# A change to a kernel

A Trainium2 kernel in raw Bass. Each change is traced through the code before it is run; then its result is given, and at the end why.

## The inputs

From the reference program:

~~~python
kernel_name = 'mk_seq_preln_d2_jaxref_r8_92dc67'
~~~

The reference program's inputs, by name, type and shape:

~~~text
L0_attn_x: float32 [8, 512, 128]
L0_attn_wq: float32 [128, 128]
L0_attn_wk: float32 [32, 128]
L0_attn_wv: float32 [32, 128]
L0_attn_wo: float32 [128, 128]
L0_ffn_router_w: float32 [128, 8]
L0_ffn_router_b: float32 [8]
L0_ffn_w1: float32 [8, 128, 1024]
L0_ffn_w2: float32 [8, 512, 128]
L1_attn_W_q: float32 [128, 128]
L1_attn_W_dkv: float32 [128, 32]
L1_attn_W_uk: float32 [32, 128]
L1_attn_W_uv: float32 [32, 128]
L1_attn_W_o: float32 [128, 128]
L1_attn_ln_gamma: float32 [32]
L1_attn_ln_beta: float32 [32]
L1_ffn_gate_w: float32 [8, 128]
L1_ffn_gate_b: float32 [8]
L1_ffn_w1: float32 [8, 128, 512]
L1_ffn_b1: float32 [8, 512]
L1_ffn_w2: float32 [8, 512, 128]
L1_ffn_b2: float32 [8, 128]
~~~

## The kernel

This version passes the check below. Parts that the changes do not touch are left out, as marked.

~~~python
import concourse.bass as bass
from concourse import mybir
from contextlib import ExitStack
from dataclasses import dataclass, field
F32 = mybir.dt.float32
BF16 = mybir.dt.bfloat16
I32 = mybir.dt.int32
ALU = mybir.AluOpType
ACT = mybir.ActivationFunctionType
AX = mybir.AxisListType.X
P = 128
BATCHES, SEQ, DIM = 8, 512, 128
QT = SEQ // P
TILES = BATCHES * QT
HEADS, HD = 16, 8
HALF_HEADS = HEADS // 2
KV0 = 4
LATENT = 32
EXPERTS = 8
FFN = 512
FCH = FFN // P
HALVES = 2
GB = BATCHES // HALVES
GT = GB * QT
TOPK = (1, 2)
SLOTS = tuple(GT * k + EXPERTS - 1 for k in TOPK)
MAXSLOTS = max(SLOTS)
EPS = 1e-5
SCALE = float(HD) ** -0.5
NEG = -3.0e38
VW = HD + 1
CW = 32
VROW = HEADS * VW + CW - VW
GROUPS = 6
RUNS_OF_Q = ((0, 3, 0, 0), (3, 2, 1, 0), (5, 1, 2, 0))
RUNS_OF_K = ((0, 3, 0, 1), (3, 2, 0, 1), (5, 1, 0, 0))
PAIRS = HEADS // 2
HALF_PAIRS = PAIRS // 2
ROWS = GROUPS * HD
MAXROWS = ROWS + 3
STACKS = 2
UNITS = (((0, 0, 0),), ((1, 0, 0),),
         ((0, 1, 0), (0, 3, 384)), ((1, 1, 0), (1, 3, 384)),
         ((0, 2, 0), (1, 2, 256)))
MASKS = {1: (2, SEQ, (0,)), 3: (2, SEQ, (0, 384)), 4: (1, 256, (0,))}
MASKS_A_QUAD = 4
C_ID, C_FIRST, C_ONE, C_RANK, C_THR, C_SLOT, C_HALF = 0, 128, 256, 264, 272, 288, 328
C_ALL = 332
M_UP, M_LOW, M_MASK_UP, M_MASK_LOW, M_TRI, MASK_COLS = 0, 128, 256, 384, 448, 576
PAIR_OF_ONES = 1.0 + 0x3F80 / 2.0 ** 23
BEHIND = 2
EXPD = 10
MAX_UNITS = sum(-(-HALF_PAIRS // (QT // (t + 1))) for t in range(QT))
FILL_SLOTS = 8
FILLS = (10.0, 11.0, 12.0, 13.0, 85.0, 95.0, 105.0, 115.0, 125.0, 135.0)
FIRST_PREP, FIRST_SCORES = 8.0, 76.0
AHEAD = (72.0, 82.0)
LAG = 3.0
LENGTHS = (36.0,) * 4 + (44.0,) * 8 + (38.0,) * 4
GAP = 0.0
HURRY = ((30.0, 30.0), (0.0, 30.0))
SCATTER = ((1.8, 1.2), (1.4, 1.0))
EXPERTS_AFTER = ((6.0, 6.0), (40.0, 6.0))
SLOT = ((2.6,2.6),(4.2,2.4))
COMBINE = ((1.6, 2.0), (2.0, 1.0))
W1_COLS = (2 * FFN, FFN + FCH + DIM)
W1_RING = (4, 6)
OUT_GROUP = 2
W1_AHEAD = 10.0
DMA = 16
@dataclass
class Use:
# ... lines 73 to 89 left out
def heads_a_bank(t):
    return SEQ // ((t + 1) * P)
class Timetable:
    def __init__(self):
        self.steps = []
    def put(self, at, kind, layer=0, b=0, x=None, y=None):
        self.steps.append(Step(kind, layer, b, x, y, at))
    def prep(self, layer, b, at, free):
        def put(after, *step):
            self.put(at + after, step[0], layer, b, *step[1:])
# ... lines 100 to 131 left out
    def maxima(self, layer, b, f, at, each):
        for t in range(QT):
            for p0 in range(0, HALF_PAIRS, heads_a_bank(t)):
                self.put(at, "max", layer, b, f, (t, p0))
                at += each
        at += 2.2
        for kind, after in (("m_hi", 0.0), ("m_mid", 1.8), ("m_park", 3.0), ("m_load", 5.2)):
            self.put(at + after, kind, layer, b, f)
        return at + 9.0
    def core(self, layer, b, at, each):
        for quad in range(4):
            for u in range(len(UNITS)):
                self.put(at, "score", layer, b, quad, u)
                at += each
            self.put(at + LAG - 1.5, "values", layer, b, quad, 0)
            self.put(at + LAG, "values", layer, b, quad, 1)
            self.put(at + LAG + 3.4, "normalise", layer, b, quad)
        at += LAG + 3.4
        self.put(at + 2.6, "turn_ctx", layer, b)
        self.put(at + 4.4, "project", layer, b)
        return at + 7.0
# ... lines 153 to 165 left out
    def scatter(self, layer, g, x, at, each):
        for t in range(QT * x, QT * x + QT):
            for k in range(TOPK[layer]):
                self.put(at, "scatter", layer, g, x, (t, k))
                at += each
        return at
    def combine(self, layer, g, x, at, each):
        for t in range(QT * x, QT * x + QT):
            for k in range(TOPK[layer]):
                self.put(at, "combine", layer, g, x, (t, k))
                at += each
        if layer == 1:
            self.put(at, "store", layer, g, x)
        return at
# ... lines 180 to 192 left out
def schedule():
    table = Timetable()
    table.put(21.5, "set_ones", x=1)
    table.put(40.0, "load_rest")
    for n, at in enumerate(FILLS):
        table.put(at, "fill", x=n)
    starts, end = [], 0.0
    for n, length in enumerate(LENGTHS):
        layer, b = n // BATCHES, n % BATCHES
        at = starts[-1] + LENGTHS[n - 1] + (GAP if n == BATCHES else 0.0) if n else FIRST_SCORES
        starts.append(at)
        if n < 2:
            table.prep(0, b, FIRST_PREP + 5.0 * b, (0.0, 0.0))
        else:
            old = starts[n - 2]
            table.prep(layer, b, at - AHEAD[layer], (old + LENGTHS[n - 2] / 2 + 2.0, old + LENGTHS[n - 2] + 2.0))
        if n == 0:
            table.maxima(layer, b, 0, at - 28.0, 1.3)
            table.maxima(layer, b, 1, at - 12.0, 1.5)
        else:
            each = min(length, LENGTHS[n - 1]) / 2 / MAX_UNITS
            table.maxima(layer, b, 0, at - MAX_UNITS * each - 11.0, each)
            table.maxima(layer, b, 1, at - 11.0, each)
        done = table.core(layer, b, at, length / 4 / len(UNITS))
        if layer == 0:
            for e in range(2):
                table.put(at + 2.0 + 16.0 * e, "load_expert", b // GB, 2 * (b % GB) + e)
        chosen = table.after(layer, b, done)
        if b % GB == GB - 1:
            g = b // GB
            for x in range(GB):
                chosen = table.scatter(layer, g, x, chosen, SCATTER[layer][g])
            end = table.experts(layer, g, max(chosen + EXPERTS_AFTER[layer][g], end + 12.0), SLOT[layer][g])
            at = end + 9.0
            for x in range(GB):
                at = table.combine(layer, g, x, at, COMBINE[layer][g])
    return sorted(table.steps, key=lambda s: s.at)
PARTS = {
    "set_ones": (("dve", 3.4),), "load_rest": (("sp", 10.0),), "fill": (("sp", 0.6),), "load_expert": (("sp", 0.5),),
    "stats": (("dve", 1.6), ("pool", 1.1)), "norm": (("pool", 1.7),), "turn": (("pe", 0.55), ("act", 0.52)),
    "q0": (("pe", 0.9), ("act", 0.52), ("dve", 0.62)), "kv0": (("pe", 1.1), ("act", 0.45), ("dve", 0.22)),
    "lat": (("pe", 0.8), ("act", 0.2)), "lat_turn": (("pe", 0.6), ("act", 0.52)), "v1": (("pe", 1.2), ("act", 0.52)),
    "rotate": (("pe", 0.95), ("dve", 0.62)), "sum": (("pool", 1.3),), "hi": (("act", 0.55), ("dve", 0.75)),
# ... lines 236 to 243 left out
    "second": (("pe", 0.9), ("dve", 0.24), ("sp", 0.5)), "combine": (("pool", 1.0), ("dve", 0.35)), "store": (("sp", 0.5),)}
PARTS_L1 = {"first": (("pe", 0.9), ("act", 1.2)), "choose": (("dve", 6.8),), "places": (("pe", 0.2), ("dve", 6.4))}
PARTS_MAX = ((("pe", 0.55), ("dve", 1.15)), (("pe", 0.38), ("dve", 1.15)), (("pe", 0.25), ("dve", 0.88)), (("pe", 0.3), ("dve", 1.15)))
LANDS = {"load_rest": 8.0, "fill": 5.0, "load_expert": 5.0, "park": 2.8, "stacks": 4.6, "m_park": 1.8, "m_load": 2.0, "scatter": 2.4,
         "fetch_w1": 4.6, "fetch": 3.0, "second": 2.4, "combine": 2.5}
RING_OF = {kind: "misc" for kind in ("turn", "q0", "kv0", "lat", "rotate", "lat_turn", "v1", "m_hi", "normalise", "values", "turn_ctx",
                                     "project", "logits", "places", "turn_rows", "second")}
RING_OF.update({kind: "pairs" for kind in ("max", "score", "first")})
RINGS = {"misc": (6, 7), "pairs": (0, 2, 4)}
NOT_BEFORE = ("set_ones", "load_rest", "fill", "load_expert")
XT_KINDS = ("turn", "turn_ctx")
HAND_OVER = 0.2
TURNED = 0.5
LATE = float("inf")
class Plan:
# ... lines 259 to 271 left out
    def parts(self, s):
        parts = (PARTS_L1 if s.layer else PARTS).get(s.kind) or PARTS[s.kind]
        if s.kind == "max":
            return PARTS_MAX[s.y[0]]
        if s.kind == "values":
            return (("pe", 1.45), *parts[1:]) if s.y else (("pe", 0.95),)
        if s.kind == "score":
            return tuple((e, us * len(MASKS[s.y][2]) if e == "pool" else us) for e, us in parts if e != "pool" or s.y in MASKS)
# ... lines 280 to 284 left out
    def rings_by_number(self):
        turn_of = {}
        for s in self.steps:
            name, size = {"score": ("expd", EXPD), "fetch": ("fetch", 2), "turn_rows": ("turn_rows", 2), "first": ("first", 2),
                          "second": ("out", 3), "fetch_w1": (f"w1{s.layer}", W1_RING[s.layer]), "combine": ("gathered", 4)
                          }.get(s.kind, (None, 1))
            if name and (s.kind != "second" or s.x % OUT_GROUP == 0):
                k = turn_of.get(name, 0)
                s.slot, s.turn = k % size, k // size
                turn_of[name] = k + 1
    def before(self, s, n):
        return self.by_kind[s.kind][s.n - n] if s.n >= n else None
    def users_of_xt(self, s):
        if s.kind == "turn_ctx":
            return [self.of("project", s.layer, s.b)]
        if s.x == "half":
            return [self.of("logits", s.layer, s.b)]
        if s.layer == 0:
            return [self.of("q0", 0, s.b), self.of("kv0", 0, s.b)]
        return [self.of("lat", 1, s.b), self.of("rotate", 1, s.b, "q", 1)]
    def needs(self, s, engine):
        of, layer, b, x, y = self.of, s.layer, s.b, s.x, s.y
        n = layer * BATCHES + b
        def at(kind, k, *rest):
            return (self.of(kind, k // BATCHES, k % BATCHES, *rest),) if k >= 0 else ()
        def done(engine, *steps):
            return [(step, engine) for step in steps if step]
        if s.kind == "stats" and engine == "dve":
# ... lines 313 to 315 left out
                return done("dve", of("project", layer, b))
            if layer:
                return done("dve", of("combine", 0, b // GB, b % GB, (QT * (b % GB) + QT - 1, 0)))
            return done("sp", of("load_rest")) if b > 1 else []
        if s.kind == "norm":
            out = done("pool", of("stats", layer, b, x))
            if x == "xn":
                out += done("pe", *at("turn", n - 1, "xn"))
            elif x == "half":
# ... lines 325 to 327 left out
                    out += done("pool", of("scatter", *last, k, (QT * k + QT - 1, TOPK[last[0]] - 1)))
            return out
        if s.kind == "turn" and engine == "pe":
            return done("pool", of("norm", layer, b, x))
        if s.kind in ("q0", "kv0"):
            if engine == "pe":
                return done("act", of("turn", 0, b, "xn"))
# ... lines 335 to 337 left out
                return out + (done("pe", *at("values", n - 3, 3, 1)) if part == "k" else [])
            return []
        if s.kind in ("lat", "rotate") and x != "k" and engine == "pe":
            return done("act", of("turn", 1, b, "xn"))
        if s.kind == "lat":
            return done("pe", of("lat_turn", 1, b - 1)) if b else []
        if s.kind == "lat_turn":
# ... lines 345 to 398 left out
            return done("act", of("turn_ctx", layer, b))
        if s.kind == "logits":
            if engine == "pe":
                return done("act", of("turn", layer, b, "half")) + (done("sp", of("load_rest")) if n == 0 else [])
            return self.route_before(s)
        if s.kind == "route" and engine == "dve":
            out = done("dve", *(of("logits", layer, GB * b + k) for k in range(GB)), self.before(of("places", layer, b), 1))
# ... lines 406 to 408 left out
        if s.kind == "places" and engine == "pe":
            return done("dve", of("choose", layer, b))
        if s.kind == "scatter":
            return done("dve", of("places", layer, b)) + done("pool", of("norm", layer, GB * b + x, "half")) + done("sp", of("fill", x=len(FILLS) - 1)) + (
                done("sp", of("fetch", 0, b, (SLOTS[0] - 1) // 4)) if layer else [])
        if s.kind == "fetch_w1":
            out = done("dve", of("places", layer, b))
# ... lines 416 to 455 left out
    def of_maximum(self, s, kind):
        return self.by_kind[kind][s.n - 1] if s.n else None
    def route_before(self, s):
        k = 2 * s.layer + s.b // GB - 1
        return [(self.of("choose", k // 2, k % 2), "dve")] if k >= 0 and s.b % GB == 0 else []
    def last_combine(self, layer, g):
        return self.of("combine", layer, g, GB - 1, (GT - 1, TOPK[layer] - 1))
    def last_first(self, s):
        return self.of("first", s.layer, s.b, min(4 * s.x + 3, SLOTS[s.layer] - 1))
    def make_orders(self):
# ... lines 466 to 473 left out
        def ready(s, engine, k):
# ... lines 475 to 486 left out
                    at = max(at, step.done.get("pe", LATE) - TURNED)
            if s.kind == "stats" and engine == "dve" and len(self.users["small"]) >= 2:
                old = self.users["small"][-2]
                at = max(at, self.of("norm", old.layer, old.b, old.x).done.get("pool", LATE))
            if engine == "pe" and s.kind in RING_OF and not (s.kind == "values" and s.y) and not (s.kind == "first" and s.layer and s.x % 2):
                at = max(at, min(bank_free[bank] for bank in RINGS[RING_OF[s.kind]]) + HAND_OVER)
            return at
# ... lines 494 to 530 left out
        if s.kind not in RING_OF:
# ... lines 532 to 549 left out
    def fill_banks(self):
        self.read_out, self.told, self.inside = [0] * 8, [0] * 8, [None] * 8
        for s in self.orders["pe"]:
            if s.kind == "values" and s.y:
                s.uses = self.of("values", s.layer, s.b, s.x, 0).uses
            else:
                s.uses = [self.fill(bank, s.kind != "values", banks) for bank, banks in s.uses]
    def fill(self, bank, told, banks):
        self.read_out[bank] += 1
        self.told[bank] += told
        use = Use(bank, [], self.read_out[bank], self.told[bank])
        for i in range(bank, bank + banks):
            if self.inside[i] and (self.inside[i].bank, self.inside[i].after) not in use.needs:
                use.needs.append((self.inside[i].bank, self.inside[i].after))
            self.inside[i] = use
        return use
    def order(self, engine):
        return self.orders[engine]
    def of(self, kind, layer=0, b=0, x=None, y=None):
        return self.place[kind, layer, b, x, y]
    def numbered(self, kind):
        return sorted((s for s in self.steps if s.kind == kind), key=lambda s: s.n)
def two_layers(nc, d):
    with ExitStack() as ctx:
        def sb(name, shape, dt=F32):
            return ctx.enter_context(nc.sbuf_tensor(name, shape, dt))
        def sem(name):
            return ctx.enter_context(nc.semaphore(name))
        def sems(name, n):
            return [sem(f"{name}{i}") for i in range(n)]
        plan = Plan()
        of = plan.of
        X = sb("X", [P, TILES, DIM])
        consts = sb("consts", [P, C_ALL])
# ... lines 584 to 588 left out
        cos_t, sin_t = sb("cos_t", [P, SEQ]), sb("sin_t", [P, SEQ])
        wq0, wo0 = sb("wq0", [P, P]), sb("wo0", [P, P])
        wkv0 = sb("wkv0", [P, 2, KV0 * HD])
        wq1, wq1_sw, wo1 = sb("wq1", [P, P]), sb("wq1_sw", [P, P]), sb("wo1", [P, P])
        wdkv = sb("wdkv", [P, LATENT])
        wu1 = sb("wu1", [LATENT, 3, P])
        ln_gb = sb("ln_gb", [P, 2, LATENT])
        router = [sb("router0", [P, EXPERTS]), sb("router1", [P, EXPERTS])]
        router_b = sb("router_b", [P, 2, EXPERTS])
# ... lines 598 to 602 left out
        values = [sb(f"values{i}", [P, QT, VROW]) for i in range(3)]
# ... lines 604 to 607 left out
        tanh_a = sb("tanh_a", [P, SEQ])[:, :]
        hidden_t = [sb(f"hidden_t{i}", [P, SEQ])[:, :] for i in range(2)]
        rows_out = [sb(f"rows_out{i}", [P, OUT_GROUP * P])[:, :] for i in range(3)]
        xn_half = sb("xn_half", [P, GT, DIM])
        gathered = [sb(f"gathered{i}", [P, DIM]) for i in range(4)]
        xn = sb("xn", [P, QT, DIM])
# ... lines 614 to 618 left out
        lat_n = sb("lat_n", [P, QT, LATENT])
# ... lines 620 to 626 left out
        ln_small = [sb(f"ln_small{i}", [P, QT, 10]) for i in range(2)]
        logits = sb("logits", [P, GT, EXPERTS])
        R = [sb(f"route{i}", [P, GT, EXPERTS]) for i in range(6)]
# ... lines 630 to 638 left out
        psum = ctx.enter_context(nc.psum_tensor("psum", [P, 8, SEQ], F32))
        bank = [psum[:, i, :] for i in range(8)]
        def dram(name, shape, dt=F32):
            return nc.dram_tensor(name, shape, dt, kind="Internal").ap()
# ... lines 643 to 648 left out
        full, read = sems("bank_full", 8), sems("bank_read", 8)
        values_made = sem("values_made")
        constants_made, ones_set = sem("constants_made"), sem("ones_set")
        settled, var_made, rest_made = sem("settled"), sem("var_made"), sem("rest_made")
        route_begun, chosen_made, placed, experts_known = (sem(n) for n in ("route_begun", "chosen_made", "placed", "experts_known"))
        combined = sem("combined")
        hi_made, mid_made, values_in = sem("hi_made"), sem("mid_made"), sem("values_in")
        max_hi, max_mid, tanh_made = sem("max_hi"), sem("max_mid"), sem("tanh_made")
        route_exp = sem("route_exp")
        values_set, zeroed, normed = sem("values_set"), sem("zeroed"), sem("normed")
        rs_made, lat_steps, lo_made, summed, max_lo, masked = sem("rs_made"), sem("lat_steps"), sem("lo_made"), sem("summed"), sem("max_lo"), sem("masked")
        x_loaded = sems("x_loaded", BATCHES)
        consts_loaded, attention_loaded, rest_loaded = sem("consts_loaded"), sem("attention_loaded"), sem("rest_loaded")
        w2_loaded, zero_filled = sems("w2_loaded", 2), sem("zero_filled")
# ... lines 663 to 665 left out
        max_parked = sems("max_parked", 2)
        scattered, gathered_in = sems("scattered", GB), sems("gathered_in", 4)
        fetched, stored, out_stored = sems("fetched", 2), sems("stored", 3), sem("out_stored")
        REST_LOADED = 15 * DMA
        W2_LOADED = EXPERTS * DMA
        ZERO_FILLED = len(FILLS) * DMA
        def batch_of(s):
            return s.layer * BATCHES + s.b
        def stack_of(s):
            return batch_of(s) % STACKS
        def stack_turn(s):
            return batch_of(s) // STACKS + 1
        def split_of(s):
            return {"q0": "q", "kv0": "k"}.get(s.kind, s.x)
        def parks_done(s):
            done = 0
            for k in range(stack_of(s), batch_of(s) + 1, STACKS):
                done += DMA * 3
            return done
        def stacks_done(name, k):
            return sum(4 * DMA if name == "k" and j < BATCHES else 2 * DMA for j in range(k % STACKS, k + 1, STACKS))
        def scores_of_earlier(s):
            k = batch_of(s) - STACKS
            quad = 3 if s.layer == 1 and k < BATCHES else 2 * s.x + 1
            return of("score", k // BATCHES, k % BATCHES, quad, len(UNITS) - 1)
# ... lines 691 to 693 left out
        def values_ready(layer, b):
            if layer == 0:
                return values_in, b + 1
            u = of("v1", 1, b).uses[0]
            return read[u.bank], u.after
        def values_used(layer, b):
            k = layer * BATCHES + b - 3
            return of("values", k // BATCHES, k % BATCHES, 3, 1).n // 2 + 1 if k >= 0 else 0
        def kv_of(layer, h):
            return h // (HEADS // KV0) if layer == 0 else h
        def k_of(layer, pair):
            return pair // (PAIRS // KV0) if layer == 0 else pair
        def rows_of_group(layer, q):
            return min(4, SLOTS[layer] - 4 * q)
        slots_in_order = [[(layer, g, x) for g in range(HALVES) for x in range(SLOTS[layer])] for layer in range(2)]
        def rows_sent(layer, g, x):
            return DMA * QT * (g + 1) if layer == 0 else DMA * QT * (HALVES + 2 * (g + 1))
        def gathers_made(layer, g, x):
            return of("combine", layer, g, x, (QT * x + QT - 1, TOPK[layer] - 1)).n + 1
        def stores_made(layer, g):
            out = [0, 0, 0]
            for s in plan.steps:
                if s.kind == "second" and s.x % OUT_GROUP == 0 and (s.layer, s.b) <= (layer, g):
                    out[s.slot] += DMA
            return out
        def fetches_made(layer, g):
            out = [0, 0]
            for s in plan.steps:
                if s.kind == "fetch" and (s.layer, s.b) <= (layer, g):
                    out[s.slot] += DMA
            return out
        block = ctx.enter_context(nc.Block())
        @block.sync
        def _(sp):
            def load_batch(b):
                sp.dma_start(X[:, QT * b:QT * b + QT, :], d["x"].rearrange("b (t p) d -> b p t d", p=P)[b]).then_inc(x_loaded[b], DMA)
            load_batch(0)
            sp.dma_start(consts[:, :], d["consts"]).then_inc(consts_loaded, DMA)
            sp.dma_start(scratch[:, 0:MASK_COLS], d["masks"]).then_inc(consts_loaded, DMA)
            for out, in_ in ((wq0[:, :], d["wq0"]), (wkv0[:, 0, :], d["wk0"]), (wkv0[:, 1, :], d["wv0"]), (wo0[:, :], d["wo0"])):
                sp.dma_start(out, in_).then_inc(attention_loaded, DMA)
            load_batch(1)
            for s in plan.order("sp"):
                i = stack_of(s)
                if s.kind == "load_rest":
                    for b in range(2, BATCHES):
                        load_batch(b)
                    for out, in_ in ((router[0][:, :], d["router0"]), (router[1][:, :], d["router1"]),
                                     (router_b[:, 0, :], d["router_b0"].partition_broadcast(P)),
                                     (router_b[:, 1, :], d["router_b1"].partition_broadcast(P)),
                                     (wq1[:, :], d["wq1"]), (wq1_sw[:, :], d["wq1_sw"]), (wo1[:, :], d["wo1"]), (wdkv[:, :], d["wdkv"]),
                                     (wu1[:, 0, :], d["wuk"]), (wu1[:, 1, :], d["wuk_sw"]), (wu1[:, 2, :], d["wuv"]),
                                     (ln_gb[:, 0, :], d["ln_gamma"].partition_broadcast(P)),
                                     (ln_gb[:, 1, :], d["ln_beta"].partition_broadcast(P)),
                                     (cos_t[:, :], d["cos"]), (sin_t[:, :], d["sin"])):
                        sp.dma_start(out, in_).then_inc(rest_loaded, DMA)
                elif s.kind == "fill":
                    if s.x == 0:
                        sp.wait_ge(zeroed, 1)
                    g, first = s.x % HALVES, s.x // HALVES * FILL_SLOTS
                    n = min(FILL_SLOTS, MAXSLOTS - first)
                    sp.dma_start(sorted_in[g][first * P:(first + n) * P, :].rearrange("(t p) d -> p t d", p=P),
                                 gathered[0][:, :].unsqueeze(1).to_broadcast([P, n, DIM])).then_inc(zero_filled, DMA)
                elif s.kind == "park":
                    out, parts = parts_out[s.x, i], parts_of[s.x][:, :, :]
                    sp.wait_ge(lo_made, s.n + 1)
                    if stack_turn(s) > 1:
                        for f in range(2):
# ... lines 762 to 852 left out
            for x in range(GB):
                sp.wait_ge(scattered[x], rows_sent(1, 1, x))
        @block.gpsimd
        def _(pool):
            for i in range(3):
                pool.memset(values[i][:, :, :], 1.0).then_inc(values_set, 1)
            pool.memset(gathered[0][:, :], 0.0).then_inc(zeroed, 1)
            pool.wait_ge(consts_loaded, 2 * DMA)
            for s in plan.order("pool"):
                if s.kind == "stats":
                    small = ln_small[s.slot]
                    pool.wait_ge(var_made, s.n + 1)
                    pool.tensor_tensor(small[:, :, 9:10], small[:, :, 8:9], consts[:, C_HALF:C_HALF + QT].unsqueeze(2),
                                       ALU.pow).then_inc(rs_made, 1)
                elif s.kind == "norm":
                    layer, b = s.layer, s.b
                    of_it = of("stats", s.layer, s.b, s.x)
                    small = ln_small[of_it.slot]
                    pool.wait_ge(rs_made, of_it.n + 1)
                    src = X[:, QT * b:QT * b + QT, :]
                    if s.x == "xn":
                        out = xn[:, :, :]
                        if (layer, b) != (0, 0):
                            v = of("turn", layer if b else 0, b - 1 if b else BATCHES - 1, "xn").uses[0]
                            pool.wait_ge(full[v.bank], v.filled)
                    elif s.x == "half":
                        x, g = b % GB, b // GB
                        out = xn_half[:, QT * x:QT * x + QT, :]
                        if (layer, g) != (0, 0):
                            pool.wait_ge(scattered[x], rows_sent(layer if g else 0, g - 1 if g else 1, x))
                    else:
                        src = out = lat_n[:, :, :]
                    for t in range(QT):
                        ins = pool.tensor_scalar(out[:, t, :], src[:, t, :], small[:, t, 6:7], small[:, t, 9:10], ALU.subtract, ALU.mult)
                    if s.x == "lat":
                        ins.then_inc(lat_steps, 1)
                        pool.wait_ge(lat_steps, 2 * b + 1)
                        pool.tensor_tensor(out, out, ln_gb[:, 0:1, :].to_broadcast([P, QT, LATENT]), ALU.mult).then_inc(lat_steps, 1)
                        pool.wait_ge(lat_steps, 2 * b + 2)
                        ins = pool.tensor_tensor(out, out, ln_gb[:, 1:2, :].to_broadcast([P, QT, LATENT]), ALU.add)
                    ins.then_inc(normed, 1)
                elif s.kind == "mid":
                    n = P if s.layer == 0 and s.x == "k" else SEQ
                    pool.wait_ge(mid_made, s.n + 1)
                    parts, rest = parts_of[s.x], rest_of[s.layer, s.x]
                    pool.tensor_tensor(parts[:, 2, 0:n], rest[:, 0:n], parts[:, 1, 0:n], ALU.subtract).then_inc(lo_made, 1)
                elif s.kind == "sum":
                    u = of("rotate", 1, s.b, s.x, 1).uses[0]
                    pool.wait_ge(read[u.bank], u.after)
                    pool.tensor_tensor(exact[:, :], rot[0][:, :], rot[1][:, :], ALU.add).then_inc(summed, 1)
                elif s.kind == "m_mid":
                    pool.wait_ge(max_mid, s.n + 1)
# ... lines 905 to 936 left out
        def _(pe):
            def room(u):
                for n, value in u.needs:
                    pe.wait_ge(read[n], value)
# ... lines 941 to 943 left out
            for s in plan.order("pe"):
# ... lines 945 to 975 left out
                elif s.kind == "rotate":
# ... lines 977 to 982 left out
                    room(u)
                    pe.matmul(bank[u.bank], pair[s.y], src).then_inc(full[u.bank], 1)
                elif s.kind == "lat_turn":
                    pe.wait_ge(normed, of("norm", 1, b, "lat").n + 1)
                    room(u)
                    for t in range(QT):
                        ins = pe.transpose(bank[u.bank][0:LATENT, t * P:(t + 1) * P], lat_n[:, t, :], ident)
# ... lines 990 to 1121 left out
        def _(act):
            def copy(out, in_):
                return act.activation(out, in_, ACT.Copy)
            act.wait_ge(values_set, 3)
            act.wait_ge(consts_loaded, 2 * DMA)
            for s in plan.order("act"):
                layer, b, i = s.layer, s.b, stack_of(s)
                u = s.uses[0] if s.uses else None
# ... lines 1130 to 1136 left out
                elif s.kind in ("q0", "kv0", "hi"):
# ... lines 1138 to 1150 left out
                    if batch_of(s):
                        before = Step("park", (batch_of(s) - 1) // BATCHES, (batch_of(s) - 1) % BATCHES, x)
                        act.wait_ge(parked[x, stack_of(before)], parks_done(before))
                    copy(parts_of[x][:, 0, 0:n], src).then_inc(hi_made, 1)
                elif s.kind == "mid":
                    n = P if layer == 0 and s.x == "k" else SEQ
# ... lines 1157 to 1159 left out
                    else:
                        act.wait_ge(rest_made, of("hi", 1, b, s.x).n + 1)
                    copy(parts_of[s.x][:, 1, 0:n], rest_of[layer, s.x][:, 0:n]).then_inc(mid_made, 1)
                elif s.kind == "lat":
                    act.wait_ge(full[u.bank], u.filled)
                    if b:
                        v = of("lat_turn", 1, b - 1).uses[0]
                        act.wait_ge(full[v.bank], v.filled)
                    copy(lat_n[:, :, :], bank[u.bank][:, 0:QT * LATENT].rearrange("p (t n) -> p t n", t=QT)).then_inc(read[u.bank], 1)
                elif s.kind == "lat_turn":
                    act.wait_ge(full[u.bank], u.filled)
# ... lines 1171 to 1228 left out
        def _(dve):
            made = [0]
            def settle(ins):
                made[0] += 1
                ins.then_inc(settled, 1)
                dve.wait_ge(settled, made[0])
            def tt(out, a, b, op):
                return dve.tensor_tensor(out, a, b, op)
            def reduce(out, in_, op, negate=False):
                return dve.tensor_reduce(out=out, in_=in_, axis=AX, op=op, negate=negate)
            def set_ones(i):
                for k in range(2):
                    dve.memset(k_stack[i][64 * k + 32:64 * k + 64, :, :].bitcast(F32), PAIR_OF_ONES).then_inc(ones_set, 1)
# ... lines 1242 to 1245 left out
            for s in plan.order("dve"):
# ... lines 1247 to 1249 left out
                    set_ones(s.x)
                elif s.kind == "stats":
                    small = ln_small[s.slot]
                    st, mv, ve = small[:, :, 0:6], small[:, :, 6:8], small[:, :, 8:9]
                    if s.x == "lat":
                        v = of("lat", 1, b).uses[0]
                        dve.wait_ge(read[v.bank], v.after)
# ... lines 1257 to 1266 left out
                    if s.n >= 2:
                        before = plan.numbered("stats")[s.n - 2]
                        dve.wait_ge(normed, of("norm", before.layer, before.b, before.x).n + 1)
                    for t in range(QT):
                        ins = dve.bn_stats(st[:, t, :], src[:, t, :])
                    settle(ins)
                    for t in range(QT):
                        ins = dve.bn_aggr(mv[:, t, :], st[:, t, :])
                    settle(ins)
                    dve.tensor_scalar(ve, mv[:, :, 1:2], EPS, None, ALU.add, ALU.bypass).then_inc(var_made, 1)
                elif s.kind in ("q0", "kv0", "hi"):
                    n = P if s.kind == "kv0" else SEQ
                    x = split_of(s)
# ... lines 1280 to 1282 left out
                    if layer == 1:
                        dve.wait_ge(lo_made, number)
                    elif b:
                        dve.wait_ge(lo_made, number - 1)
                    if s.kind == "hi":
                        tt(rest, exact[:, :], hi, ALU.subtract).then_inc(rest_made, 1)
# ... lines 1289 to 1339 left out
                    def wide(ap):
                        return ap.unsqueeze(2).to_broadcast(shape)
# ... lines 1342 to 1351 left out
                    def wide(ap):
                        return ap.unsqueeze(2).to_broadcast(shape)
# ... lines 1354 to 1375 left out
                    def et(ap):
                        return ap.rearrange("p (e t) -> p e t", e=EXPERTS)
# ... lines 1378 to 1440 left out
def constants():
# ... lines 1442 to 1446 left out
    half = p % (P // 2)
# ... lines 1448 to 1458 left out
    half = HD // 2
# ... lines 1460 to 1462 left out
    sin, cos = np.sin(ang).T, np.cos(ang).T
    cos_t = np.tile(np.concatenate([cos, cos], 0), (HEADS, 1))
    sin_t = np.tile(np.concatenate([-sin, sin], 0), (HEADS, 1))
    return c, masks, np.ascontiguousarray(cos_t, np.float32), np.ascontiguousarray(sin_t, np.float32)
def kernel(**inputs):
# ... lines 1468 to 1474 left out
    c, masks, cos_t, sin_t = constants()
# ... lines 1476 to 1487 left out
    d = {k: nc.dram_tensor(f"in_{k}", v.shape, mybir.dt.from_np(v.dtype), kind="ExternalInput").ap() for k, v in arrays.items()}
    d["out"] = nc.dram_tensor("out_0", (BATCHES, SEQ, DIM), F32, kind="ExternalOutput").ap()
# ... lines 1490 to 1493 left out
~~~

## The check

Each version is built for the chip and then run in the instruction-level simulator with its race detector on. The run must end, and the outputs must be finite and agree with the reference within bounds. A version can fail by a data race, a semaphore race, a deadlock, NaN or inf, wrong values, a read of memory that it has not written, or a refusal by the build. The simulator fills memory that was never written with NaN and refuses most reads of bytes that still belong to an earlier tile.

## Change 1, to the kernel above

~~~diff
--- before.py
+++ after.py
@@ -52,8 +52,11 @@
 EXPD = 10
 MAX_UNITS = sum(-(-HALF_PAIRS // (QT // (t + 1))) for t in range(QT))
 FILL_SLOTS = 8
-FILLS = (10.0, 11.0, 12.0, 13.0, 85.0, 95.0, 105.0, 115.0, 125.0, 135.0)
-FIRST_PREP, FIRST_SCORES = 8.0, 76.0
+REST_LOADS, REST_AT = 15, 6.5
+X_LOADS = (5.5, 6.0, 55.0, 56.0, 90.0, 91.0)
+FILLS = (75.0, 80.0, 85.0, 90.0, 95.0, 100.0, 105.0, 115.0, 125.0, 135.0)
+FIRST_PREP = 8.0
+FIRST_SCORES = 76.0
 AHEAD = (72.0, 82.0)
 LAG = 3.0
 LENGTHS = (36.0,) * 4 + (44.0,) * 8 + (38.0,) * 4
@@ -193,7 +196,10 @@
 def schedule():
     table = Timetable()
     table.put(21.5, "set_ones", x=1)
-    table.put(40.0, "load_rest")
+    for b in range(2, BATCHES):
+        table.put(X_LOADS[b - 2], "load_x", x=b)
+    for n in range(REST_LOADS):
+        table.put(REST_AT + 0.4 * n, "load_rest", x=n)
     for n, at in enumerate(FILLS):
         table.put(at, "fill", x=n)
     starts, end = [], 0.0
@@ -228,8 +234,8 @@
                 at = table.combine(layer, g, x, at, COMBINE[layer][g])
     return sorted(table.steps, key=lambda s: s.at)
 PARTS = {
-    "set_ones": (("dve", 3.4),), "load_rest": (("sp", 10.0),), "fill": (("sp", 0.6),), "load_expert": (("sp", 0.5),),
-    "stats": (("dve", 1.6), ("pool", 1.1)), "norm": (("pool", 1.7),), "turn": (("pe", 0.55), ("act", 0.52)),
+    "set_ones": (("dve", 3.4),), "load_rest": (("sp", 0.47),), "load_x": (("sp", 0.65),), "fill": (("sp", 0.6),), "load_expert": (("sp", 0.5),),
+    "stats": (("dve", 2.0),), "norm": (("act", 1.5),), "turn": (("pe", 0.55), ("act", 0.52)),
     "q0": (("pe", 0.9), ("act", 0.52), ("dve", 0.62)), "kv0": (("pe", 1.1), ("act", 0.45), ("dve", 0.22)),
     "lat": (("pe", 0.8), ("act", 0.2)), "lat_turn": (("pe", 0.6), ("act", 0.52)), "v1": (("pe", 1.2), ("act", 0.52)),
     "rotate": (("pe", 0.95), ("dve", 0.62)), "sum": (("pool", 1.3),), "hi": (("act", 0.55), ("dve", 0.75)),
@@ -244,13 +250,13 @@
     "second": (("pe", 0.9), ("dve", 0.24), ("sp", 0.5)), "combine": (("pool", 1.0), ("dve", 0.35)), "store": (("sp", 0.5),)}
 PARTS_L1 = {"first": (("pe", 0.9), ("act", 1.2)), "choose": (("dve", 6.8),), "places": (("pe", 0.2), ("dve", 6.4))}
 PARTS_MAX = ((("pe", 0.55), ("dve", 1.15)), (("pe", 0.38), ("dve", 1.15)), (("pe", 0.25), ("dve", 0.88)), (("pe", 0.3), ("dve", 1.15)))
-LANDS = {"load_rest": 8.0, "fill": 5.0, "load_expert": 5.0, "park": 2.8, "stacks": 4.6, "m_park": 1.8, "m_load": 2.0, "scatter": 2.4,
+LANDS = {"load_rest": 8.0, "load_x": 5.0, "fill": 5.0, "load_expert": 5.0, "park": 2.8, "stacks": 4.6, "m_park": 1.8, "m_load": 2.0, "scatter": 2.4,
          "fetch_w1": 4.6, "fetch": 3.0, "second": 2.4, "combine": 2.5}
 RING_OF = {kind: "misc" for kind in ("turn", "q0", "kv0", "lat", "rotate", "lat_turn", "v1", "m_hi", "normalise", "values", "turn_ctx",
                                      "project", "logits", "places", "turn_rows", "second")}
 RING_OF.update({kind: "pairs" for kind in ("max", "score", "first")})
 RINGS = {"misc": (6, 7), "pairs": (0, 2, 4)}
-NOT_BEFORE = ("set_ones", "load_rest", "fill", "load_expert")
+NOT_BEFORE = ("set_ones", "load_x", "load_rest", "fill", "load_expert")
 XT_KINDS = ("turn", "turn_ctx")
 HAND_OVER = 0.2
 TURNED = 0.5
@@ -273,6 +279,8 @@
         parts = (PARTS_L1 if s.layer else PARTS).get(s.kind) or PARTS[s.kind]
         if s.kind == "max":
             return PARTS_MAX[s.y[0]]
+        if s.kind == "norm" and s.x == "lat":
+            return (("act", 1.2), ("pool", 1.1))
         if s.kind == "values":
             return (("pe", 1.45), *parts[1:]) if s.y else (("pe", 0.95),)
         if s.kind == "score":
@@ -316,9 +324,11 @@
                 return done("dve", of("project", layer, b))
             if layer:
                 return done("dve", of("combine", 0, b // GB, b % GB, (QT * (b % GB) + QT - 1, 0)))
-            return done("sp", of("load_rest")) if b > 1 else []
+            return done("sp", of("load_x", x=b)) if b > 1 else []
         if s.kind == "norm":
-            out = done("pool", of("stats", layer, b, x))
+            if engine == "pool":
+                return []
+            out = done("dve", of("stats", layer, b, x))
             if x == "xn":
                 out += done("pe", *at("turn", n - 1, "xn"))
             elif x == "half":
@@ -328,7 +338,7 @@
                     out += done("pool", of("scatter", *last, k, (QT * k + QT - 1, TOPK[last[0]] - 1)))
             return out
         if s.kind == "turn" and engine == "pe":
-            return done("pool", of("norm", layer, b, x))
+            return done("act", of("norm", layer, b, x))
         if s.kind in ("q0", "kv0"):
             if engine == "pe":
                 return done("act", of("turn", 0, b, "xn"))
@@ -338,7 +348,8 @@
                 return out + (done("pe", *at("values", n - 3, 3, 1)) if part == "k" else [])
             return []
         if s.kind in ("lat", "rotate") and x != "k" and engine == "pe":
-            return done("act", of("turn", 1, b, "xn"))
+            out = done("act", of("turn", 1, b, "xn"))
+            return out + (done("pe", of("lat_turn", 1, b - 1)) if s.kind == "lat" and b else [])
         if s.kind == "lat":
             return done("pe", of("lat_turn", 1, b - 1)) if b else []
         if s.kind == "lat_turn":
@@ -399,7 +410,7 @@
             return done("act", of("turn_ctx", layer, b))
         if s.kind == "logits":
             if engine == "pe":
-                return done("act", of("turn", layer, b, "half")) + (done("sp", of("load_rest")) if n == 0 else [])
+                return done("act", of("turn", layer, b, "half")) + (done("sp", of("load_rest", x=REST_LOADS - 1)) if n == 0 else [])
             return self.route_before(s)
         if s.kind == "route" and engine == "dve":
             out = done("dve", *(of("logits", layer, GB * b + k) for k in range(GB)), self.before(of("places", layer, b), 1))
@@ -409,7 +420,7 @@
         if s.kind == "places" and engine == "pe":
             return done("dve", of("choose", layer, b))
         if s.kind == "scatter":
-            return done("dve", of("places", layer, b)) + done("pool", of("norm", layer, GB * b + x, "half")) + done("sp", of("fill", x=len(FILLS) - 1)) + (
+            return done("dve", of("places", layer, b)) + done("act", of("norm", layer, GB * b + x, "half")) + done("sp", of("fill", x=len(FILLS) - 1)) + (
                 done("sp", of("fetch", 0, b, (SLOTS[0] - 1) // 4)) if layer else [])
         if s.kind == "fetch_w1":
             out = done("dve", of("places", layer, b))
@@ -487,7 +498,7 @@
                     at = max(at, step.done.get("pe", LATE) - TURNED)
             if s.kind == "stats" and engine == "dve" and len(self.users["small"]) >= 2:
                 old = self.users["small"][-2]
-                at = max(at, self.of("norm", old.layer, old.b, old.x).done.get("pool", LATE))
+                at = max(at, self.of("norm", old.layer, old.b, old.x).done.get("act", LATE))
             if engine == "pe" and s.kind in RING_OF and not (s.kind == "values" and s.y) and not (s.kind == "first" and s.layer and s.x % 2):
                 at = max(at, min(bank_free[bank] for bank in RINGS[RING_OF[s.kind]]) + HAND_OVER)
             return at
@@ -649,14 +660,14 @@
         full, read = sems("bank_full", 8), sems("bank_read", 8)
         values_made = sem("values_made")
         constants_made, ones_set = sem("constants_made"), sem("ones_set")
-        settled, var_made, rest_made = sem("settled"), sem("var_made"), sem("rest_made")
+        settled, stats_made, rest_made = sem("settled"), sem("stats_made"), sem("rest_made")
         route_begun, chosen_made, placed, experts_known = (sem(n) for n in ("route_begun", "chosen_made", "placed", "experts_known"))
         combined = sem("combined")
         hi_made, mid_made, values_in = sem("hi_made"), sem("mid_made"), sem("values_in")
         max_hi, max_mid, tanh_made = sem("max_hi"), sem("max_mid"), sem("tanh_made")
-        route_exp = sem("route_exp")
-        values_set, zeroed, normed = sem("values_set"), sem("zeroed"), sem("normed")
-        rs_made, lat_steps, lo_made, summed, max_lo, masked = sem("rs_made"), sem("lat_steps"), sem("lo_made"), sem("summed"), sem("max_lo"), sem("masked")
+        route_exp, normed = sem("route_exp"), sem("normed")
+        values_set, zeroed, lat_made = sem("values_set"), sem("zeroed"), sem("lat_made")
+        lat_scaled, lo_made, summed, max_lo, masked = sem("lat_scaled"), sem("lo_made"), sem("summed"), sem("max_lo"), sem("masked")
         x_loaded = sems("x_loaded", BATCHES)
         consts_loaded, attention_loaded, rest_loaded = sem("consts_loaded"), sem("attention_loaded"), sem("rest_loaded")
         w2_loaded, zero_filled = sems("w2_loaded", 2), sem("zero_filled")
@@ -666,7 +677,7 @@
         max_parked = sems("max_parked", 2)
         scattered, gathered_in = sems("scattered", GB), sems("gathered_in", 4)
         fetched, stored, out_stored = sems("fetched", 2), sems("stored", 3), sem("out_stored")
-        REST_LOADED = 15 * DMA
+        REST_LOADED = REST_LOADS * DMA
         W2_LOADED = EXPERTS * DMA
         ZERO_FILLED = len(FILLS) * DMA
         def batch_of(s):
@@ -733,20 +744,19 @@
             for out, in_ in ((wq0[:, :], d["wq0"]), (wkv0[:, 0, :], d["wk0"]), (wkv0[:, 1, :], d["wv0"]), (wo0[:, :], d["wo0"])):
                 sp.dma_start(out, in_).then_inc(attention_loaded, DMA)
             load_batch(1)
+            rest = ((wq1[:, :], d["wq1"]), (wq1_sw[:, :], d["wq1_sw"]), (wdkv[:, :], d["wdkv"]), (router[0][:, :], d["router0"]),
+                    (router[1][:, :], d["router1"]), (router_b[:, 0, :], d["router_b0"].partition_broadcast(P)),
+                    (router_b[:, 1, :], d["router_b1"].partition_broadcast(P)), (wo1[:, :], d["wo1"]),
+                    (wu1[:, 0, :], d["wuk"]), (wu1[:, 1, :], d["wuk_sw"]), (wu1[:, 2, :], d["wuv"]),
+                    (ln_gb[:, 0, :], d["ln_gamma"].partition_broadcast(P)), (ln_gb[:, 1, :], d["ln_beta"].partition_broadcast(P)),
+                    (cos_t[:, :], d["cos"]), (sin_t[:, :], d["sin"]))
             for s in plan.order("sp"):
                 i = stack_of(s)
-                if s.kind == "load_rest":
-                    for b in range(2, BATCHES):
-                        load_batch(b)
-                    for out, in_ in ((router[0][:, :], d["router0"]), (router[1][:, :], d["router1"]),
-                                     (router_b[:, 0, :], d["router_b0"].partition_broadcast(P)),
-                                     (router_b[:, 1, :], d["router_b1"].partition_broadcast(P)),
-                                     (wq1[:, :], d["wq1"]), (wq1_sw[:, :], d["wq1_sw"]), (wo1[:, :], d["wo1"]), (wdkv[:, :], d["wdkv"]),
-                                     (wu1[:, 0, :], d["wuk"]), (wu1[:, 1, :], d["wuk_sw"]), (wu1[:, 2, :], d["wuv"]),
-                                     (ln_gb[:, 0, :], d["ln_gamma"].partition_broadcast(P)),
-                                     (ln_gb[:, 1, :], d["ln_beta"].partition_broadcast(P)),
-                                     (cos_t[:, :], d["cos"]), (sin_t[:, :], d["sin"])):
-                        sp.dma_start(out, in_).then_inc(rest_loaded, DMA)
+                if s.kind == "load_x":
+                    load_batch(s.x)
+                elif s.kind == "load_rest":
+                    out, in_ = rest[s.x]
+                    sp.dma_start(out, in_).then_inc(rest_loaded, DMA)
                 elif s.kind == "fill":
                     if s.x == 0:
                         sp.wait_ge(zeroed, 1)
@@ -859,38 +869,13 @@
             pool.memset(gathered[0][:, :], 0.0).then_inc(zeroed, 1)
             pool.wait_ge(consts_loaded, 2 * DMA)
             for s in plan.order("pool"):
-                if s.kind == "stats":
-                    small = ln_small[s.slot]
-                    pool.wait_ge(var_made, s.n + 1)
-                    pool.tensor_tensor(small[:, :, 9:10], small[:, :, 8:9], consts[:, C_HALF:C_HALF + QT].unsqueeze(2),
-                                       ALU.pow).then_inc(rs_made, 1)
-                elif s.kind == "norm":
-                    layer, b = s.layer, s.b
-                    of_it = of("stats", s.layer, s.b, s.x)
-                    small = ln_small[of_it.slot]
-                    pool.wait_ge(rs_made, of_it.n + 1)
-                    src = X[:, QT * b:QT * b + QT, :]
-                    if s.x == "xn":
-                        out = xn[:, :, :]
-                        if (layer, b) != (0, 0):
-                            v = of("turn", layer if b else 0, b - 1 if b else BATCHES - 1, "xn").uses[0]
-                            pool.wait_ge(full[v.bank], v.filled)
-                    elif s.x == "half":
-                        x, g = b % GB, b // GB
-                        out = xn_half[:, QT * x:QT * x + QT, :]
-                        if (layer, g) != (0, 0):
-                            pool.wait_ge(scattered[x], rows_sent(layer if g else 0, g - 1 if g else 1, x))
-                    else:
-                        src = out = lat_n[:, :, :]
-                    for t in range(QT):
-                        ins = pool.tensor_scalar(out[:, t, :], src[:, t, :], small[:, t, 6:7], small[:, t, 9:10], ALU.subtract, ALU.mult)
-                    if s.x == "lat":
-                        ins.then_inc(lat_steps, 1)
-                        pool.wait_ge(lat_steps, 2 * b + 1)
-                        pool.tensor_tensor(out, out, ln_gb[:, 0:1, :].to_broadcast([P, QT, LATENT]), ALU.mult).then_inc(lat_steps, 1)
-                        pool.wait_ge(lat_steps, 2 * b + 2)
-                        ins = pool.tensor_tensor(out, out, ln_gb[:, 1:2, :].to_broadcast([P, QT, LATENT]), ALU.add)
-                    ins.then_inc(normed, 1)
+                if s.kind == "norm":
+                    b = s.b
+                    out = lat_n[:, :, :]
+                    pool.wait_ge(normed, s.n + 1)
+                    pool.tensor_tensor(out, out, ln_gb[:, 0:1, :].to_broadcast([P, QT, LATENT]), ALU.mult).then_inc(lat_scaled, 1)
+                    pool.wait_ge(lat_scaled, b + 1)
+                    pool.tensor_tensor(out, out, ln_gb[:, 1:2, :].to_broadcast([P, QT, LATENT]), ALU.add).then_inc(lat_made, 1)
                 elif s.kind == "mid":
                     n = P if s.layer == 0 and s.x == "k" else SEQ
                     pool.wait_ge(mid_made, s.n + 1)
@@ -983,7 +968,7 @@
                     room(u)
                     pe.matmul(bank[u.bank], pair[s.y], src).then_inc(full[u.bank], 1)
                 elif s.kind == "lat_turn":
-                    pe.wait_ge(normed, of("norm", 1, b, "lat").n + 1)
+                    pe.wait_ge(lat_made, b + 1)
                     room(u)
                     for t in range(QT):
                         ins = pe.transpose(bank[u.bank][0:LATENT, t * P:(t + 1) * P], lat_n[:, t, :], ident)
@@ -1123,6 +1108,7 @@
             def copy(out, in_):
                 return act.activation(out, in_, ACT.Copy)
             act.wait_ge(values_set, 3)
+            act.activation(tanh_a[:, 0:1], values[0][:, 0, 0:1], ACT.Tanh)
             act.wait_ge(consts_loaded, 2 * DMA)
             for s in plan.order("act"):
                 layer, b, i = s.layer, s.b, stack_of(s)
@@ -1160,6 +1146,26 @@
                     else:
                         act.wait_ge(rest_made, of("hi", 1, b, s.x).n + 1)
                     copy(parts_of[s.x][:, 1, 0:n], rest_of[layer, s.x][:, 0:n]).then_inc(mid_made, 1)
+                elif s.kind == "norm":
+                    of_it = of("stats", layer, b, s.x)
+                    small = ln_small[of_it.slot]
+                    act.wait_ge(stats_made, of_it.n + 1)
+                    src = X[:, QT * b:QT * b + QT, :]
+                    if s.x == "xn":
+                        out = xn[:, :, :]
+                        if (layer, b) != (0, 0):
+                            v = of("turn", layer if b else 0, b - 1 if b else BATCHES - 1, "xn").uses[0]
+                            act.wait_ge(full[v.bank], v.filled)
+                    elif s.x == "half":
+                        x, g = b % GB, b // GB
+                        out = xn_half[:, QT * x:QT * x + QT, :]
+                        if (layer, g) != (0, 0):
+                            act.wait_ge(scattered[x], rows_sent(layer if g else 0, g - 1 if g else 1, x))
+                    else:
+                        src = out = lat_n[:, :, :]
+                    for t in range(QT):
+                        ins = act.activation(out[:, t, :], src[:, t, :], ACT.Identity, bias=small[:, t, 9:10], scale=small[:, t, 8:9])
+                    ins.then_inc(normed, 1)
                 elif s.kind == "lat":
                     act.wait_ge(full[u.bank], u.filled)
                     if b:
@@ -1250,7 +1256,7 @@
                     set_ones(s.x)
                 elif s.kind == "stats":
                     small = ln_small[s.slot]
-                    st, mv, ve = small[:, :, 0:6], small[:, :, 6:8], small[:, :, 8:9]
+                    st, mv, scale, shift = small[:, :, 0:6], small[:, :, 6:8], small[:, :, 8:9], small[:, :, 9:10]
                     if s.x == "lat":
                         v = of("lat", 1, b).uses[0]
                         dve.wait_ge(read[v.bank], v.after)
@@ -1273,7 +1279,8 @@
                     for t in range(QT):
                         ins = dve.bn_aggr(mv[:, t, :], st[:, t, :])
                     settle(ins)
-                    dve.tensor_scalar(ve, mv[:, :, 1:2], EPS, None, ALU.add, ALU.bypass).then_inc(var_made, 1)
+                    settle(dve.tensor_scalar(scale, mv[:, :, 1:2], EPS, -0.5, ALU.add, ALU.mult))
+                    dve.scalar_tensor_tensor(out=shift, in0=mv[:, :, 0:1], scalar=-1.0, in1=scale, op0=ALU.mult, op1=ALU.mult).then_inc(stats_made, 1)
                 elif s.kind in ("q0", "kv0", "hi"):
                     n = P if s.kind == "kv0" else SEQ
                     x = split_of(s)
~~~

### Trace

1. Hunks in order.
   - Constants: `REST_LOADS, REST_AT`, `X_LOADS` and a new `FILLS` alter the SP timetable. `FIRST_PREP` and `FIRST_SCORES` keep their values.
   - `schedule`: six `load_x` steps and fifteen `load_rest` steps replace one `load_rest`.
   - `PARTS`, `LANDS`, `NOT_BEFORE`: `stats` becomes DVE only; `norm` becomes ACT, with a Pool part for "lat".
   - `needs`, `ready`: norm dependencies move from pool to act; PE `lat` also needs the previous `lat_turn`.
   - Semaphores: `var_made`, `rs_made`, `lat_steps` go; `stats_made`, `lat_scaled`, `lat_made` come.
   - SP: loads issued one per step from the list `rest`.
   - Pool: the `pow` and the normalising `tensor_scalar` go; the lat gamma/beta pair stays.
   - PE: `lat_turn` waits on `lat_made`.
   - ACT: a warm-up Tanh into `tanh_a[:, 0:1]`, and the `norm` branch.
   - DVE: the end of `stats` now makes `scale` (column 8) and `shift` (column 9).

2. SP loads. Do the counts still match? `rest` holds wq1, wq1_sw, wdkv, two routers, two biases, wo1, three wu1 pieces, gamma, beta, cos and sin, which is 15 entries. `REST_LOADED` = 15·16 = 240, as before. `load_x` covers b = 2..7, with 0 and 1 loaded before the loop, so each `x_loaded[b]` gets 16 once. The destinations are the same tensors as before; only the order differs.

3. Fills. There are ten entries in both versions, so `ZERO_FILLED` = 160 stands. g = x % 2 and first = x//2·8 give 0..32, and `MAXSLOTS` = 16·2 + 7 = 39, so the last n is 7. The source is `gathered[0]`, zeroed by Pool and waited for at x = 0. Could a combine overwrite `gathered[0]` before a late fill has read it? Scatter needs `fill x=9` in the plan, and the last fill time stays 135.0. The scatter and combine waits are in lines left out.

4. Pool's removed waits. They were `var_made`, `rs_made`, the `full` of the previous turn for xn, `scattered[x]` for half, and `lat_steps`. ACT's norm has `stats_made`, the same `full[v.bank]`, and the same `scattered[x]` values, so the WAR protection of `xn` and `xn_half` moves with the writer. For lat, Pool waits `normed >= s.n + 1`, multiplies, increments `lat_scaled`, waits `b + 1`, adds, and increments `lat_made`. At b = 0 the values are 1 and 1; at b = 7 they are 8 and 8. One engine increments each, once per batch.

5. `lat_n` across batches. ACT copies lat(b) only after `full` of lat_turn(b−1), which PE issues after `lat_made >= b`. DVE stats on lat wait for `read[v.bank]`, and ACT's in-place norm waits for `stats_made`. PE's read waits for `lat_made >= b + 1`, after both Pool operations. The chain closes without the old waits.

6. `normed` numbering. The DVE reuse wait is `normed >= of("norm", before...).n + 1`. ACT increments once for every norm, on the last of four activations, and its queue is strict FIFO. The number assignment that counts is in `make_orders`, left out; it served this semaphore in the same way when Pool incremented it.

7. Does scatter's read of `xn_half` still follow the write now made by ACT? Scatter's own wait lines are left out. The plan puts scatter after `places`, which follows `choose`, `route`, `logits`, the PE `turn` of half, and so the norm. The printed lines show no break.

8. Warm-up Tanh. It reads `values[0][:, 0, 0:1]`, which the Pool memset to 1.0; ACT waits `values_set >= 3` first. It writes 1 column of `tanh_a`, a buffer whose later uses come after much ordered work. Could `values[0]` be rewritten under this read? The first writer of values in batch 0 depends on kv0 matmuls, which depend on ACT's own later `turn` copy.

9. ACT norm formula: `Identity, bias=small[:, t, 9:10], scale=small[:, t, 8:9]`. ACTIVATE computes func(scale·in + bias), with [P,1] pointers allowed, so the result is x·scale + shift. For layer normalisation scale must be (var + eps)^(−1/2) and shift −mean·scale.

10. Does DVE produce those? `bn_stats`, `bn_aggr` settle, giving mv column 0 = mean and column 1 = variance. Then `settle(dve.tensor_scalar(scale, mv[:, :, 1:2], EPS, -0.5, ALU.add, ALU.mult))`. The two operations run in sequence: (var + 1e-5), then **multiplied** by −0.5. The old path did `tensor_scalar(ve, ..., EPS, None, ALU.add, ALU.bypass)` and then Pool's `tensor_tensor(..., ALU.pow)` with `consts[:, C_HALF:...]` as exponent. The new code multiplies where a power is needed.

11. Worked numbers: var = 1, mean = 0 gives scale = −0.500005 in place of about +0.999995. With var = 4 it gives −2 in place of +0.5. Is a reciprocal square root applied anywhere afterwards? `shift` is computed as (mean·−1)·scale, ACT applies Identity, Pool only scales by gamma and adds beta. No line restores the root. For every positive variance the sign is inverted and the magnitude wrong, except the magnitude where v^1.5 = 2.

12. Ordering of those two operations: `scale` is settled before `scalar_tensor_tensor` reads it, and columns 8 and 9 are distinct, so no stale read. Operands are fp32 in SBUF at the same partitions, [P, 4, 1] each, and two immediates on `tensor_scalar` are ordinary. No build refusal follows from these lines.

13. Are the results finite? Scale is a linear function of variance, with no division or root. Normalised rows become −0.5·(var + eps)·(x − mean), roughly cubic in x, applied per layer; moderate inputs stay far inside fp32 range. Flipped rows change attention scores, router choices and expert inputs, so wrong rows reach the stored output. Slot capacity does not depend on which experts win: GT·k + 7 slots cover any split.

14. PE's added `lat` need is only a plan edge: lat(b) after lat_turn(b−1) on the same engine, matching ACT's existing wait on that turn. It tends to remove a cycle.

15. Weighing: the moved waits close on printed lines, with scatter's resting partly on unseen ones. The certain fault on every schedule is `ALU.mult` with −0.5 in `stats`. The forecast is a run that ends with finite outputs far from the reference.

Verdict before the run: it gives wrong values (chance of passing: 3 in 100).

### Result

The version produced NaN or inf.

~~~text
NonfiniteError: dt.float32@psum_set:[[4096, 128], [1, 1024]]_acted has 177 nonfinite elements, 0.135040283203125%
~~~

## Trying a fix

Steps 10 and 11 found the `ALU.mult` fault. The message names a `psum` access of 128 partitions by 1024 columns: 177 nonfinite elements, 0.135 percent. Likely the wrongly scaled rows overflow downstream. `scale` must be (variance + EPS) to the power -0.5, made before `shift`.

~~~diff
--- before.py
+++ after.py
@@ -1280,5 +1280,5 @@
                         ins = dve.bn_aggr(mv[:, t, :], st[:, t, :])
                     settle(ins)
-                    settle(dve.tensor_scalar(scale, mv[:, :, 1:2], EPS, -0.5, ALU.add, ALU.mult))
+                    settle(dve.tensor_scalar(scale, mv[:, :, 1:2], EPS, -0.5, ALU.add, ALU.pow))
                     dve.scalar_tensor_tensor(out=shift, in0=mv[:, :, 0:1], scalar=-1.0, in1=scale, op0=ALU.mult, op1=ALU.mult).then_inc(stats_made, 1)
                 elif s.kind in ("q0", "kv0", "hi"):
~~~

With `ALU.pow`, column 8 holds the reciprocal root and `shift` becomes minus mean times it, so ACT's Identity gives normalised rows again. No count, wait or tile changes. The remaining risks are a refusal of `pow` on this engine, since the old code used it only on Pool, and a second fault in left-out scatter or load waits that the nonfinite values hid. Both look small. Chance of passing: 91 in 100.

The patched version was refused by the build.

~~~text
DOES NOT COMPILE: (TensorScalarPtr: I-20178)Source Kernel "kernel:"File "kernel.py",line 1282 [INTERNAL_ERROR] [NCC_IXCG864] ISA check failed
 6# 0x0000563054EDE59B in bin/walrus_driver
[cut]
~~~

### A second try, on top of the first

The first cause stands, but its patch fell short: no values were computed. The cut message names a `TensorScalarPtr` at line 1282, which is the patched `settle(dve.tensor_scalar(scale, ...` line, and says its ISA check failed. With `ALU.mult` in the second place that line passed the build, so `ALU.pow` in this VectorE instruction is what the check refuses. The kernel before the change raised to the power on Pool, by `tensor_tensor` against `consts[:, C_HALF:C_HALF + QT]`, and built. A repair has to take the root on Pool again and still hand ACT a scale and a shift. DVE can make variance plus EPS and the negated mean; Pool the power, then the product; ACT keeps the normalisation. The plan must give `stats` its Pool part and `norm` that dependency.

~~~diff
--- before.py
+++ after.py
@@ -236,5 +236,5 @@
 PARTS = {
     "set_ones": (("dve", 3.4),), "load_rest": (("sp", 0.47),), "load_x": (("sp", 0.65),), "fill": (("sp", 0.6),), "load_expert": (("sp", 0.5),),
-    "stats": (("dve", 2.0),), "norm": (("act", 1.5),), "turn": (("pe", 0.55), ("act", 0.52)),
+    "stats": (("dve", 2.0), ("pool", 1.3)), "norm": (("act", 1.5),), "turn": (("pe", 0.55), ("act", 0.52)),
     "q0": (("pe", 0.9), ("act", 0.52), ("dve", 0.62)), "kv0": (("pe", 1.1), ("act", 0.45), ("dve", 0.22)),
     "lat": (("pe", 0.8), ("act", 0.2)), "lat_turn": (("pe", 0.6), ("act", 0.52)), "v1": (("pe", 1.2), ("act", 0.52)),
@@ -329,5 +329,5 @@
             if engine == "pool":
                 return []
-            out = done("dve", of("stats", layer, b, x))
+            out = done("pool", of("stats", layer, b, x))
             if x == "xn":
                 out += done("pe", *at("turn", n - 1, "xn"))
@@ -662,4 +662,5 @@
         constants_made, ones_set = sem("constants_made"), sem("ones_set")
         settled, stats_made, rest_made = sem("settled"), sem("stats_made"), sem("rest_made")
+        rs_steps = sem("rs_steps")
         route_begun, chosen_made, placed, experts_known = (sem(n) for n in ("route_begun", "chosen_made", "placed", "experts_known"))
         combined = sem("combined")
@@ -870,5 +871,12 @@
             pool.wait_ge(consts_loaded, 2 * DMA)
             for s in plan.order("pool"):
-                if s.kind == "norm":
+                if s.kind == "stats":
+                    small = ln_small[s.slot]
+                    pool.wait_ge(stats_made, s.n + 1)
+                    pool.tensor_tensor(small[:, :, 9:10], small[:, :, 8:9], consts[:, C_HALF:C_HALF + QT].unsqueeze(2),
+                                       ALU.pow).then_inc(rs_steps, 1)
+                    pool.wait_ge(rs_steps, 2 * s.n + 1)
+                    pool.tensor_tensor(small[:, :, 8:9], small[:, :, 5:6], small[:, :, 9:10], ALU.mult).then_inc(rs_steps, 1)
+                elif s.kind == "norm":
                     b = s.b
                     out = lat_n[:, :, :]
@@ -1150,5 +1158,5 @@
                     of_it = of("stats", layer, b, s.x)
                     small = ln_small[of_it.slot]
-                    act.wait_ge(stats_made, of_it.n + 1)
+                    act.wait_ge(rs_steps, 2 * of_it.n + 2)
                     src = X[:, QT * b:QT * b + QT, :]
                     if s.x == "xn":
@@ -1165,5 +1173,5 @@
                         src = out = lat_n[:, :, :]
                     for t in range(QT):
-                        ins = act.activation(out[:, t, :], src[:, t, :], ACT.Identity, bias=small[:, t, 9:10], scale=small[:, t, 8:9])
+                        ins = act.activation(out[:, t, :], src[:, t, :], ACT.Identity, bias=small[:, t, 8:9], scale=small[:, t, 9:10])
                     ins.then_inc(normed, 1)
                 elif s.kind == "lat":
@@ -1257,5 +1265,5 @@
                 elif s.kind == "stats":
                     small = ln_small[s.slot]
-                    st, mv, scale, shift = small[:, :, 0:6], small[:, :, 6:8], small[:, :, 8:9], small[:, :, 9:10]
+                    st, mv, ve, minus_mean = small[:, :, 0:6], small[:, :, 6:8], small[:, :, 8:9], small[:, :, 5:6]
                     if s.x == "lat":
                         v = of("lat", 1, b).uses[0]
@@ -1280,6 +1288,6 @@
                         ins = dve.bn_aggr(mv[:, t, :], st[:, t, :])
                     settle(ins)
-                    settle(dve.tensor_scalar(scale, mv[:, :, 1:2], EPS, -0.5, ALU.add, ALU.pow))
-                    dve.scalar_tensor_tensor(out=shift, in0=mv[:, :, 0:1], scalar=-1.0, in1=scale, op0=ALU.mult, op1=ALU.mult).then_inc(stats_made, 1)
+                    settle(dve.tensor_scalar(minus_mean, mv[:, :, 0:1], -1.0, None, ALU.mult, ALU.bypass))
+                    dve.tensor_scalar(ve, mv[:, :, 1:2], EPS, None, ALU.add, ALU.bypass).then_inc(stats_made, 1)
                 elif s.kind in ("q0", "kv0", "hi"):
                     n = P if s.kind == "kv0" else SEQ
~~~

Pool's power is the form that built before, and the other new operations are plain multiplies. Column 5 is free once `bn_aggr` has settled; `rs_steps` rises by two for each `stats`, on Pool alone, so ACT reads both columns after they land, and `normed` guards their reuse. The risks are that the left-out planner orders Pool's `stats` otherwise than by number, which the original code also relied on, and a second fault hidden in left-out lines. Chance of passing: 82 in 100.

The patched version passed the check.

The run confirms that the patch cures the fault in the simulator; it was not run on a chip. It gives up DVE-only `stats`: Pool has the root again, and a new product that makes the shift. The normalisation stays on ACT. The `settle` on `minus_mean` is more order than needed, since `ve` does not read it. The plan hunks were not tested alone. "the other new operations are plain multiplies" is false: `ve` is an add of `EPS`. "A repair has to take the root on Pool again" is too strong: the refusal rules out only that DVE form, and the Trainium skill's page "ScalarE: Activation LUTs" names a reciprocal on VectorE followed by a `Sqrt` ACTIVATE as another way (not tried here). The overflow path in the first cause was a guess.

## Why change 1 failed

ACT's `Identity` applies the scale and shift as handed over, so the power must be taken before `norm`. Before the change DVE stored var + eps, Pool took the power, and `var_made` and `rs_made` ordered them. The first try's refusal adds a second rule: the build's ISA check does not accept `ALU.add, ALU.pow` in this DVE `tensor_scalar`. Pool's `tensor_tensor` with `ALU.pow` builds.

With v = var + eps, a normalised row is off by the factor -0.5·v^1.5. The sign cancels in a product of two such rows of equal v, which is off by 0.25·v^3: 0.25 at v = 1, 16 at v = 4, 250 at v = 10. The message does not name the instruction. Likely it is the exponential of the score pairs, overflowing fp32 above about 88.7; why the subtracted maximum does not prevent this is in lines left out. A chip runs the same wrong formula, so it would be harmed too (not run).

The trace in hindsight. Steps 10 and 11 found the true cause. Step 13 went wrong: "moderate inputs stay far inside fp32 range" tested only the normalised rows and carried that over to everything downstream. In layer 0 the rows feed q and k, whose product has degree six in x, and softmax takes an exponential, which leaves fp32 near 88.7. The printed `MASKS` and the steps `max`, `score` and `normalise` point to a softmax with masking, so finiteness had to stay open. Step 15's forecast of finite outputs, and with it the verdict's class of wrong values, rested on step 13 and was false, though the forecast of a failure held.

Step 12 cleared the line for the build with `ALU.mult` in it; that did not carry over to `ALU.pow`, as the first try showed. The patched version's pass shows no second fault in the rest of the change under this check.

To carry over. When a normalisation's power is replaced by another ALU operation, evaluate the new scale at several variances, then carry the error through the products into any exponential before calling the result finite. When restoring the power, use an engine and instruction form that is known to build, or count an untried form as a build risk.
